# A change to a kernel

A Trainium2 kernel in raw Bass. Each change is traced through the code before it is run; then its result is given, and at the end why.

## The inputs

From the reference program:

~~~python
kernel_name = 'mk_conv_seq_d1_conv_nchw128_1a1f66'
_drawn_inputs = setup_inputs
def setup_inputs(seed: int = 0):
    np.random.seed(seed)
    _w = jnp.asarray
    def _rec_inputs():
        import jax
        import jax.numpy as jnp
        _gk = jax.random.key(seed)
        x = -0.0003957 + 1 * jax.random.normal(jax.random.fold_in(_gk, 1), (32, 128, 56, 56), jnp.float32)
        return x
    x = _rec_inputs()
    def _L0_conv_setup():
        import jax, jax.numpy as jnp
        import numpy as np
        POOL_K = 8
        THRESH = 0.05
        EPS = 1e-05
        def _round_ste(x):
            return x + jax.lax.stop_gradient(jnp.round(x) - x)
        def _quant_act_uint(x, scale, bits):
            n = 2.0 ** bits - 1.0
            return jnp.clip(_round_ste(x / scale), 0.0, n) * scale
        def _quant_weight_per_oc(w, bits):
            n = 2.0 ** (bits - 1) - 1.0
            s = jnp.max(jnp.abs(w), axis=(1, 2, 3), keepdims=True) / n
            return jnp.clip(_round_ste(w / s), -n, n) * s
        def _conv(x, w):
            return jax.lax.conv_general_dilated(x, w, window_strides=(1, 1), padding=((1, 1), (1, 1)), dimension_numbers=('NCHW', 'OIHW', 'NCHW'))
        def _predictor_mask(x):
            B, C, H, W = x.shape
            pooled = x.reshape(B, C, H // POOL_K, POOL_K, W // POOL_K, POOL_K).mean(axis=(3, 5))
            m = pooled >= THRESH
            m = jnp.repeat(jnp.repeat(m, POOL_K, axis=2), POOL_K, axis=3)
            return jax.lax.stop_gradient(m)
        key = jax.random.key(seed)
        k1, k2, k3 = jax.random.split(key, 3)
        x = jax.random.normal(k1, (32, 128, 56, 56), jnp.float32)
        w_high = jax.random.normal(k2, (128, 128, 3, 3), jnp.float32) * 0.05
        w_low = jax.random.normal(k3, (128, 128, 3, 3), jnp.float32) * 0.05
        return {'x': x, 'w_high': w_high, 'w_low': w_low, 'act_scale_high': jnp.float32(0.02), 'act_scale_low': jnp.float32(0.04)}
    _L0_conv_all = _L0_conv_setup()
    _L0_conv_in = {k: v for k, v in _L0_conv_all.items() if k in ('w_high', 'w_low', 'act_scale_high', 'act_scale_low', )}
    del _L0_conv_all
    return {
        "x": x,
        "L0_conv_w_high": _L0_conv_in["w_high"],
        "L0_conv_w_low": _L0_conv_in["w_low"],
        "L0_conv_act_scale_high": _L0_conv_in["act_scale_high"],
        "L0_conv_act_scale_low": _L0_conv_in["act_scale_low"],
    }
def setup_inputs(seed=0):
    import zlib
    import numpy as np
    out = dict(_drawn_inputs(seed))
    spreads = {}
    factors = {}
    for name, (base, spread) in spreads.items():
        noise = np.random.default_rng([zlib.crc32(name.encode()), seed]).standard_normal(out[name].shape)
        drawn = base * np.exp(spread * noise) if base else spread * noise
        out[name] = jnp.asarray(drawn.astype(out[name].dtype))
    for name, factor in factors.items():
        out[name] = (out[name] * factor).astype(out[name].dtype)
    return out
~~~

## The kernel

This version passes the check below.

~~~python
from contextlib import ExitStack
import concourse.bass as bass
from concourse import mybir
ALU = mybir.AluOpType
ACT = mybir.ActivationFunctionType
AX = mybir.AxisListType
F32 = mybir.dt.float32
BF16 = mybir.dt.bfloat16
I16 = mybir.dt.int16
POOL = 8
THRESH = 0.05
EPS = 1e-5
TAPS = 9
BITS = {"h": (8, 8), "l": (4, 4)}
def conv_program(nc, x, w_high, w_low, scale_high, scale_low, y):
    B, C, H, W = x.shape
    OC = w_high.shape[0]
    P = 128
    assert C == P and OC == P and H % POOL == 0 and W % POOL == 0 and B % 2 == 0
    BY, BX = H // POOL, W // POOL
    HW = H * W
    ROWS = POOL
    NB = H // ROWS
    N = ROWS * W
    assert N <= 512
    PITCH = W + 2
    PLANE = (H + 2) * PITCH + 4
    PAIRS = 4
    HALF = 4
    xd = x.rearrange("b c h w -> b c (h w)")
    yd = y.rearrange("b c h w -> b c (h w)")
    with ExitStack() as ctx:
        def sb(name, shape, dt):
            return ctx.enter_context(nc.sbuf_tensor(name, shape, dt))
        def sem(name):
            return ctx.enter_context(nc.semaphore(name))
        psum = ctx.enter_context(nc.psum_tensor("psum", [P, 2 * PAIRS, 512], F32))
        xbuf = [sb(f"xbuf{p}", [P, HW], F32) for p in range(2)]
        ybuf = [sb(f"ybuf{p}", [P, HW], F32) for p in range(2)]
        rounded = {k: sb(f"rounded_{k}", [P, HW], I16) for k in "hl"}
        clipped = {k: sb(f"clipped_{k}", [P, HW], BF16) for k in "hl"}
        plane = {k: [sb(f"plane_{k}{p}", [P, PLANE], BF16) for p in range(2)] for k in "hl"}
        pooled = sb("pooled", [P, BY, BX], F32)
        mask = {k: sb(f"mask_{k}", [P, BY, W], BF16) for k in "hl"}
        wraw = {k: sb(f"wraw_{k}", [P, C, TAPS], F32) for k in "hl"}
        wint = {k: sb(f"wint_{k}", [P, C, TAPS], I16) for k in "hl"}
        wq = {k: sb(f"wq_{k}", [P, TAPS, C], BF16) for k in "hl"}
        wT = {k: sb(f"wT_{k}", [P, TAPS, OC], BF16) for k in "hl"}
        ident = sb("ident", [P, P], BF16)
        act_scale = {k: sb(f"act_scale_{k}", [P, 1], F32) for k in "hl"}
        inv_act = {k: sb(f"inv_act_{k}", [P, 1], F32) for k in "hl"}
        eps_int = {k: sb(f"eps_int_{k}", [P, 1], I16) for k in "hl"}
        q_eps = {k: sb(f"q_eps_{k}", [P, 1], F32) for k in "hl"}
        neg_q_eps = {k: sb(f"neg_q_eps_{k}", [P, 1], F32) for k in "hl"}
        w_scale = {k: sb(f"w_scale_{k}", [P, 1], F32) for k in "hl"}
        w_inv = {k: sb(f"w_inv_{k}", [P, 1], F32) for k in "hl"}
        w_sum = {k: sb(f"w_sum_{k}", [P, 1], F32) for k in "hl"}
        out_scale = {k: sb(f"out_scale_{k}", [P, 1], F32) for k in "hl"}
        bias_part = {k: sb(f"bias_part_{k}", [P, 1], F32) for k in "hl"}
        bias = sb("bias", [P, 1], F32)
        s_scales = sem("scales_loaded")
        s_w = {k: sem(f"w_loaded_{k}") for k in "hl"}
        s_ident = sem("ident_ready")
        s_chain = sem("setup_chain")
        s_setup = sem("setup_done")
        s_wq = {k: sem(f"wq_ready_{k}") for k in "hl"}
        s_wt = {k: sem(f"w_transposed_{k}") for k in "hl"}
        s_wT = {k: sem(f"wT_ready_{k}") for k in "hl"}
        s_x = [sem(f"x_loaded{p}") for p in range(2)]
        s_pooled = sem("x_pooled")
        s_mask = sem("masks_ready")
        s_round = {k: sem(f"rounded_ready_{k}") for k in "hl"}
        s_clip = {k: sem(f"clipped_ready_{k}") for k in "hl"}
        s_plane = {k: sem(f"plane_ready_{k}") for k in "hl"}
        s_high = sem("high_product")
        s_low = sem("low_product")
        s_part = sem("high_scaled")
        s_y = sem("y_ready")
        s_stored = [sem(f"y_stored{p}") for p in range(2)]
        block = ctx.enter_context(nc.Block())
        def inside(k, p):
            return plane[k][p][:, PITCH + 2:PITCH + 2 + H * PITCH].rearrange("p (h w) -> p h w", w=PITCH)[:, :, 0:W]
        def tap(k, p, b, t):
            at = (b * ROWS + t // 3) * PITCH + 1 + t % 3
            return plane[k][p][:, at:at + ROWS * PITCH].rearrange("p (h w) -> p h w", w=PITCH)[:, :, 0:W]
        def first_image(n):
            return isinstance(n, int) and n == 0
        def early(n):
            return isinstance(n, int) and n < 2
        def loaded(i):
            return 16 * i + 16
        def over_images(eng, body):
            body(0, 0, True)
            body(0, 1, True)
            with eng.Fori(1, B // 2 - 1) as i:
                body(i, 0, True)
                body(i, 1, True)
            body(B // 2 - 1, 0, True)
            body(B // 2 - 1, 1, False)
        @block.sync
        def _(sp):
            for k, w in (("h", w_high), ("l", w_low)):
                sp.dma_start(wraw[k][:, :, :].rearrange("p c t -> p (c t)"),
                             w.rearrange("o c a b -> o (c a b)")).then_inc(s_w[k], 16)
            for p in range(2):
                sp.dma_start(xbuf[p][:, :], xd[p, :, :]).then_inc(s_x[p], 16)
            def step(i, p, load):
                n = 2 * i + p
                sp.wait_ge(s_y, n * NB + HALF)
                sp.dma_start(yd[bass.ds(n, 1), :, 0:HALF * N].rearrange("b c n -> (b c) n"),
                             ybuf[p][:, 0:HALF * N]).then_inc(s_stored[p], 16)
                if load:
                    sp.wait_ge(s_pooled, n + 1)
                    sp.wait_ge(s_round["l"], n + 1)
                    sp.dma_start(xbuf[p][:, :], xd[bass.ds(n + 2, 1), :, :].rearrange("b c n -> (b c) n")
                                 ).then_inc(s_x[p], 16)
                sp.wait_ge(s_y, (n + 1) * NB)
                sp.dma_start(yd[bass.ds(n, 1), :, HALF * N:HW].rearrange("b c n -> (b c) n"),
                             ybuf[p][:, HALF * N:HW]).then_inc(s_stored[p], 16)
            with sp.Fori(0, B // 2 - 1) as i:
                step(i, 0, True)
                step(i, 1, True)
            step(B // 2 - 1, 0, False)
            step(B // 2 - 1, 1, False)
            for p in range(2):
                sp.wait_ge(s_stored[p], 32 * (B // 2))
        @block.gpsimd
        def _(pool):
            nc.gpsimd.memset(ident[:, :], 0.0).then_inc(s_ident, 1)
            pool.wait_ge(s_ident, 1)
            nc.gpsimd.affine_select(out=ident[:, :], in_=ident[:, :], compare_op=ALU.not_equal, fill=1.0,
                                    base=0, pattern=[[-1, P]], channel_multiplier=1).then_inc(s_ident, 1)
        @block.tensor
        def _(pe):
            pe.wait_ge(s_ident, 2)
            for n, k in enumerate("hl"):
                pe.wait_ge(s_wq[k], 1)
                for t in range(TAPS):
                    bank = psum[:, 2 * n + t // 8, :].bitcast(BF16)
                    last = nc.tensor.transpose(bank[:, (t % 8) * OC:(t % 8 + 1) * OC], wq[k][:, t, :], ident[:, :])
                last.then_inc(s_wt[k], 1)
            for k in "hl":
                pe.wait_ge(s_wT[k], 2)
            def body(i, p, _):
                n = 2 * i + p
                for b in range(NB):
                    pair = b % PAIRS
                    back = PAIRS if b >= PAIRS else NB - max(c for c in range(NB) if c % PAIRS == pair) + b
                    if b >= PAIRS or not first_image(n):
                        pe.wait_ge(s_y, n * NB + b - back + 1)
                    for k, done in (("h", s_high), ("l", s_low)):
                        if b == 0:
                            pe.wait_ge(s_plane[k], n + 1)
                        for t in range(TAPS):
                            last = nc.tensor.matmul(
                                psum[:, 2 * pair + (k == "l"), 0:N],
                                wT[k][:, t, :], tap(k, p, b, t), start=(t == 0), stop=(t == TAPS - 1))
                        last.then_inc(done, 1)
            over_images(pe, body)
        @block.scalar
        def _(act):
            for k, s in (("h", scale_high), ("l", scale_low)):
                act.dma_start(act_scale[k][:, :], s.to_broadcast([P, 1])).then_inc(s_scales, 16)
            for n, k in enumerate("hl"):
                act.wait_ge(s_wt[k], 1)
                for t0, t1 in ((0, 8), (8, TAPS)):
                    bank = psum[:, 2 * n + t0 // 8, :].bitcast(BF16)
                    nc.scalar.copy(wT[k][:, t0:t1, :], bank[:, 0:(t1 - t0) * OC].rearrange("p (t o) -> p t o", o=OC)
                                   ).then_inc(s_wT[k], 1)
            def quantise(k, i, p):
                act.wait_ge(s_x[p], loaded(i))
                n = 2 * i + p
                if not first_image(n):
                    act.wait_ge(s_clip[k], n)
                nc.scalar.activation(rounded[k][:, :], xbuf[p][:, :], ACT.Relu,
                                     scale=inv_act[k][:, 0:1]).then_inc(s_round[k], 1)
            act.wait_ge(s_setup, 1)
            quantise("h", 0, 0)
            quantise("l", 0, 0)
            def body(i, p, more):
                n = 2 * i + p
                for b in range(NB):
                    if more and b == 1:
                        quantise("h", i + p, 1 - p)
                    if more and b == 3:
                        quantise("l", i + p, 1 - p)
                    if b == 0 and not early(n):
                        act.wait_ge(s_stored[p], 32 * i)
                    act.wait_ge(s_high, n * NB + b + 1)
                    nc.scalar.activation(ybuf[p][:, b * N:(b + 1) * N], psum[:, 2 * (b % PAIRS), 0:N], ACT.Identity,
                                         bias=bias[:, 0:1], scale=out_scale["h"][:, 0:1]).then_inc(s_part, 1)
            over_images(act, body)
        @block.vector
        def _(dve):
            chain = [0]
            def link(ins):
                chain[0] += 1
                ins.then_inc(s_chain, 1)
                dve.wait_ge(s_chain, chain[0])
            dve.wait_ge(s_scales, 32)
            for k in "hl":
                top = 2.0 ** BITS[k][0] - 1.0
                link(nc.vector.reciprocal(inv_act[k][:, :], act_scale[k][:, :]))
                link(nc.vector.tensor_scalar(eps_int[k][:, :], inv_act[k][:, :], EPS, 0.0, ALU.mult, ALU.max))
                link(nc.vector.tensor_scalar(q_eps[k][:, :], eps_int[k][:, :], top, None, ALU.min))
                link(nc.vector.tensor_scalar(neg_q_eps[k][:, :], q_eps[k][:, :], -1.0, None, ALU.mult))
                for p in range(2):
                    link(nc.vector.memset(plane[k][p][:, :], 0.0))
                    link(nc.vector.tensor_scalar(plane[k][p][:, :], plane[k][p][:, :], neg_q_eps[k][:, 0:1], None,
                                                 ALU.add))
            for k in "hl":
                top = 2.0 ** (BITS[k][1] - 1) - 1.0
                dve.wait_ge(s_w[k], 16)
                link(nc.vector.tensor_reduce(w_inv[k][:, :], wraw[k][:, :, :].rearrange("p c t -> p (c t)"), AX.X,
                                             ALU.max, apply_absolute_value=True))
                link(nc.vector.tensor_scalar(w_scale[k][:, :], w_inv[k][:, :], 1.0 / top, None, ALU.mult))
                link(nc.vector.reciprocal(w_inv[k][:, :], w_scale[k][:, :]))
                link(nc.vector.tensor_scalar(wint[k][:, :, :], wraw[k][:, :, :], w_inv[k][:, 0:1], None, ALU.mult))
                nc.vector.tensor_scalar(wq[k][:, :, :].rearrange("p t c -> p c t"), wint[k][:, :, :], top, -top,
                                        ALU.min, ALU.max).then_inc(s_wq[k], 1)
                dve.wait_ge(s_wq[k], 1)
                link(nc.vector.tensor_reduce(w_sum[k][:, :], wq[k][:, :, :].rearrange("p t c -> p (t c)"), AX.X,
                                             ALU.add))
                link(nc.vector.tensor_tensor(out_scale[k][:, :], w_scale[k][:, :], act_scale[k][:, :], ALU.mult))
                link(nc.vector.tensor_tensor(bias_part[k][:, :], w_sum[k][:, :], q_eps[k][:, :], ALU.mult))
                link(nc.vector.tensor_tensor(bias_part[k][:, :], bias_part[k][:, :], out_scale[k][:, :], ALU.mult))
            nc.vector.tensor_tensor(bias[:, :], bias_part["h"][:, :], bias_part["l"][:, :], ALU.add
                                    ).then_inc(s_setup, 1)
            def pool_image(i, p):
                dve.wait_ge(s_x[p], loaded(i))
                nc.vector.tensor_reduce(pooled[:, :, :],
                                        xbuf[p][:, :].rearrange("p (a y b x) -> p a b y x", y=POOL, b=BX, x=POOL),
                                        AX.XY, ALU.add).then_inc(s_pooled, 1)
            def masks(n):
                dve.wait_ge(s_pooled, n + 1)
                for k, op in (("h", ALU.is_ge), ("l", ALU.is_lt)):
                    nc.vector.tensor_scalar(
                        mask[k][:, :, :].rearrange("p a (b x) -> p (a b) x", x=POOL),
                        pooled[:, :, :].rearrange("p a b -> p (a b)").unsqueeze(2).to_broadcast([P, BY * BX, POOL]),
                        1.0 / POOL ** 2, THRESH, ALU.mult, op).then_inc(s_mask, 1)
            def clip(k, n):
                dve.wait_ge(s_round[k], n + 1)
                nc.vector.tensor_scalar(clipped[k][:, :], rounded[k][:, :], 2.0 ** BITS[k][0] - 1.0,
                                        q_eps[k][:, 0:1], ALU.min, ALU.subtract).then_inc(s_clip[k], 1)
            def apply_mask(k, n, p):
                dve.wait_ge(s_clip[k], n + 1)
                dve.wait_ge(s_mask, 2 * (n + 1))
                if not early(n):
                    dve.wait_ge(s_low, (n - 1) * NB)
                nc.vector.tensor_tensor(
                    inside(k, p).rearrange("p (a y) w -> p a y w", y=POOL),
                    clipped[k][:, :].rearrange("p (a y w) -> p a y w", y=POOL, w=W),
                    mask[k][:, :, :].unsqueeze(2).to_broadcast([P, BY, POOL, W]),
                    ALU.mult).then_inc(s_plane[k], 1)
            pool_image(0, 0)
            masks(0)
            for k in "hl":
                clip(k, 0)
                apply_mask(k, 0, 0)
            def body(i, p, more):
                n = 2 * i + p
                for b in range(NB):
                    if more:
                        if b == 0:
                            pool_image(i + p, 1 - p)
                        if b == 1:
                            masks(n + 1)
                        if b == 2:
                            clip("h", n + 1)
                        if b == 3:
                            apply_mask("h", n + 1, 1 - p)
                        if b == 4:
                            clip("l", n + 1)
                        if b == 5:
                            apply_mask("l", n + 1, 1 - p)
                    dve.wait_ge(s_low, n * NB + b + 1)
                    dve.wait_ge(s_part, n * NB + b + 1)
                    part = ybuf[p][:, b * N:(b + 1) * N]
                    nc.vector.scalar_tensor_tensor(part, psum[:, 2 * (b % PAIRS) + 1, 0:N], out_scale["l"][:, 0:1],
                                                   part, ALU.mult, ALU.add).then_inc(s_y, 1)
            over_images(dve, body)
def kernel(x, L0_conv_w_high, L0_conv_w_low, L0_conv_act_scale_high, L0_conv_act_scale_low):
    import numpy as np
    import concourse.bacc as bacc
    from concourse.bass_utils import run_bass_kernel_spmd
    nc = bacc.Bacc("TRN2", target_bir_lowering=False, num_devices=1)
    arrays, args = {}, []
    for name, a in (("x", x), ("w_high", L0_conv_w_high), ("w_low", L0_conv_w_low),
                    ("act_scale_high", L0_conv_act_scale_high), ("act_scale_low", L0_conv_act_scale_low)):
        a = np.ascontiguousarray(a)
        if a.ndim < 2:
            a = a.reshape(1, 1)
        arrays[name] = a
        args.append(nc.dram_tensor(name, a.shape, mybir.dt.from_np(a.dtype), kind="ExternalInput").ap())
    b, _, h, w = arrays["x"].shape
    y = nc.dram_tensor("y", (b, arrays["w_high"].shape[0], h, w), F32, kind="ExternalOutput").ap()
    conv_program(nc, *args, y)
    result = run_bass_kernel_spmd(nc, [arrays], core_ids=[0])
    return result.results[0]["y"]
~~~

## The check

Each version is built for the chip and then run in the instruction-level simulator with its race detector on. The run must end, and the outputs must be finite and agree with the reference within bounds. A version can fail by a data race, a semaphore race, a deadlock, NaN or inf, wrong values, a read of memory that it has not written, or a refusal by the build. The simulator fills memory that was never written with NaN and refuses most reads of bytes that still belong to an earlier tile.

## Change 1, to the kernel above

~~~diff
--- before.py
+++ after.py
@@ -5,7 +5,7 @@
 ACT = mybir.ActivationFunctionType
 AX = mybir.AxisListType
 F32 = mybir.dt.float32
-BF16 = mybir.dt.bfloat16
+F16 = mybir.dt.float16
 I16 = mybir.dt.int16
 POOL = 8
 THRESH = 0.05
@@ -16,17 +16,26 @@
     B, C, H, W = x.shape
     OC = w_high.shape[0]
     P = 128
-    assert C == P and OC == P and H % POOL == 0 and W % POOL == 0 and B % 2 == 0
+    assert C == P and OC == P and H == 56 and W % POOL == 0 and B % 2 == 0 and B >= 6
     BY, BX = H // POOL, W // POOL
     HW = H * W
     ROWS = POOL
-    NB = H // ROWS
     N = ROWS * W
     assert N <= 512
     PITCH = W + 2
     PLANE = (H + 2) * PITCH + 4
     PAIRS = 4
-    HALF = 4
+    BANDS = (("direct", 16), ("winograd", 0), ("direct", 40), ("winograd", 24), ("direct", 48))
+    WINO = [row for kind, row in BANDS if kind == "winograd"]
+    NW = len(WINO)
+    WSTEP = (WINO[1] - WINO[0]) * PITCH
+    UNITS = [(row, j) for kind, row in BANDS for j in ((None,) if kind == "direct" else range(4))]
+    NU = len(UNITS)
+    FIRST_STORE = 24
+    FIRST_APPLY = 4
+    EXTRA = 2 * 3
+    MATS = TAPS + EXTRA
+    BORDERS = 4 * 6
     xd = x.rearrange("b c h w -> b c (h w)")
     yd = y.rearrange("b c h w -> b c (h w)")
     with ExitStack() as ctx:
@@ -37,52 +46,78 @@
         psum = ctx.enter_context(nc.psum_tensor("psum", [P, 2 * PAIRS, 512], F32))
         xbuf = [sb(f"xbuf{p}", [P, HW], F32) for p in range(2)]
         ybuf = [sb(f"ybuf{p}", [P, HW], F32) for p in range(2)]
+        half_sum = sb("half_sum", [P, BY, POOL // 2 * W], F32)
         rounded = {k: sb(f"rounded_{k}", [P, HW], I16) for k in "hl"}
-        clipped = {k: sb(f"clipped_{k}", [P, HW], BF16) for k in "hl"}
-        plane = {k: [sb(f"plane_{k}{p}", [P, PLANE], BF16) for p in range(2)] for k in "hl"}
+        clipped = {k: sb(f"clipped_{k}", [P, HW], F16) for k in "hl"}
+        plane = {k: [sb(f"plane_{k}{p}", [P, PLANE], F16) for p in range(2)] for k in "hl"}
+        v03 = {k: [sb(f"v03_{k}{p}", [P, NW, (2 * ROWS + 1) * PITCH + 4], F16) for p in range(2)] for k in "hl"}
+        v1 = {k: [sb(f"v1_{k}{p}", [P, NW, ROWS * PITCH + 4], F16) for p in range(2)] for k in "hl"}
+        v2 = {k: [sb(f"v2_{k}{p}", [P, NW, ROWS * PITCH + 4], F16) for p in range(2)] for k in "hl"}
         pooled = sb("pooled", [P, BY, BX], F32)
-        mask = {k: sb(f"mask_{k}", [P, BY, W], BF16) for k in "hl"}
+        mask = {k: sb(f"mask_{k}", [P, BY, W], F16) for k in "hl"}
+        parts = [sb(f"parts{w}", [P, 4, N], F32) for w in range(NW)]
+        sums = [sb(f"sums{w}", [P, 2, N], F32) for w in range(NW)]
+        PART_AT = (0, 2, 3, 1)
         wraw = {k: sb(f"wraw_{k}", [P, C, TAPS], F32) for k in "hl"}
         wint = {k: sb(f"wint_{k}", [P, C, TAPS], I16) for k in "hl"}
-        wq = {k: sb(f"wq_{k}", [P, TAPS, C], BF16) for k in "hl"}
-        wT = {k: sb(f"wT_{k}", [P, TAPS, OC], BF16) for k in "hl"}
-        ident = sb("ident", [P, P], BF16)
+        wq = {k: sb(f"wq_{k}", [P, MATS, C], F16) for k in "hl"}
+        g02 = {k: sb(f"g02_{k}", [P, 3, C], F16) for k in "hl"}
+        half_g1 = {k: sb(f"half_g1_{k}", [P, 3, C], F16) for k in "hl"}
+        wT = {k: sb(f"wT_{k}", [P, MATS, OC], F16) for k in "hl"}
+        ident = sb("ident", [P, P], F16)
+        zero = sb("zero", [P, 1], F16)
         act_scale = {k: sb(f"act_scale_{k}", [P, 1], F32) for k in "hl"}
         inv_act = {k: sb(f"inv_act_{k}", [P, 1], F32) for k in "hl"}
         eps_int = {k: sb(f"eps_int_{k}", [P, 1], I16) for k in "hl"}
         q_eps = {k: sb(f"q_eps_{k}", [P, 1], F32) for k in "hl"}
         neg_q_eps = {k: sb(f"neg_q_eps_{k}", [P, 1], F32) for k in "hl"}
+        w_max = {k: sb(f"w_max_{k}", [P, 1], F32) for k in "hl"}
         w_scale = {k: sb(f"w_scale_{k}", [P, 1], F32) for k in "hl"}
         w_inv = {k: sb(f"w_inv_{k}", [P, 1], F32) for k in "hl"}
         w_sum = {k: sb(f"w_sum_{k}", [P, 1], F32) for k in "hl"}
         out_scale = {k: sb(f"out_scale_{k}", [P, 1], F32) for k in "hl"}
+        neg_out_scale = {k: sb(f"neg_out_scale_{k}", [P, 1], F32) for k in "hl"}
         bias_part = {k: sb(f"bias_part_{k}", [P, 1], F32) for k in "hl"}
         bias = sb("bias", [P, 1], F32)
         s_scales = sem("scales_loaded")
         s_w = {k: sem(f"w_loaded_{k}") for k in "hl"}
         s_ident = sem("ident_ready")
         s_chain = sem("setup_chain")
-        s_setup = sem("setup_done")
+        s_act = sem("act_scales_ready")
+        s_border = sem("borders_ready")
+        s_out_scales = sem("out_scales_ready")
         s_wq = {k: sem(f"wq_ready_{k}") for k in "hl"}
         s_wt = {k: sem(f"w_transposed_{k}") for k in "hl"}
         s_wT = {k: sem(f"wT_ready_{k}") for k in "hl"}
         s_x = [sem(f"x_loaded{p}") for p in range(2)]
+        s_half = sem("half_sums_ready")
         s_pooled = sem("x_pooled")
         s_mask = sem("masks_ready")
         s_round = {k: sem(f"rounded_ready_{k}") for k in "hl"}
         s_clip = {k: sem(f"clipped_ready_{k}") for k in "hl"}
         s_plane = {k: sem(f"plane_ready_{k}") for k in "hl"}
+        s_v = {k: sem(f"v_ready_{k}") for k in "hl"}
         s_high = sem("high_product")
         s_low = sem("low_product")
         s_part = sem("high_scaled")
-        s_y = sem("y_ready")
+        s_both = sem("both_scaled")
+        s_sums = sem("sums_ready")
+        s_merged = sem("band_merged")
         s_stored = [sem(f"y_stored{p}") for p in range(2)]
         block = ctx.enter_context(nc.Block())
-        def inside(k, p):
-            return plane[k][p][:, PITCH + 2:PITCH + 2 + H * PITCH].rearrange("p (h w) -> p h w", w=PITCH)[:, :, 0:W]
-        def tap(k, p, b, t):
-            at = (b * ROWS + t // 3) * PITCH + 1 + t % 3
-            return plane[k][p][:, at:at + ROWS * PITCH].rearrange("p (h w) -> p h w", w=PITCH)[:, :, 0:W]
+        def rows(buf, at, count, step=1):
+            return buf[:, at:at + count * step * PITCH].rearrange("p (h s w) -> p h s w", s=step, w=PITCH)[:, :, 0, 0:W]
+        def moving(k, p, row, j, t):
+            if j is None:
+                return rows(plane[k][p], (row + t // 3) * PITCH + 1 + t % 3, ROWS)
+            w = WINO.index(row)
+            if j in (1, 2):
+                return rows((v1, v2)[j - 1][k][p][:, w, :], 1 + t, ROWS)
+            return rows(v03[k][p][:, w, :], (j // 3) * PITCH + 1 + t, ROWS, 2)
+        def stationary(k, j, t):
+            if j is None:
+                return wT[k][:, t, :]
+            return wT[k][:, {0: 0, 1: TAPS, 2: TAPS + 3, 3: 6}[j] + t, :]
         def first_image(n):
             return isinstance(n, int) and n == 0
         def early(n):
@@ -90,83 +125,139 @@
         def loaded(i):
             return 16 * i + 16
         def over_images(eng, body):
-            body(0, 0, True)
-            body(0, 1, True)
+            body(0, 0, 2)
+            body(0, 1, 2)
             with eng.Fori(1, B // 2 - 1) as i:
-                body(i, 0, True)
-                body(i, 1, True)
-            body(B // 2 - 1, 0, True)
-            body(B // 2 - 1, 1, False)
+                body(i, 0, 2)
+                body(i, 1, 2)
+            body(B // 2 - 1, 0, 1)
+            body(B // 2 - 1, 1, 0)
         @block.sync
         def _(sp):
-            for k, w in (("h", w_high), ("l", w_low)):
-                sp.dma_start(wraw[k][:, :, :].rearrange("p c t -> p (c t)"),
-                             w.rearrange("o c a b -> o (c a b)")).then_inc(s_w[k], 16)
-            for p in range(2):
-                sp.dma_start(xbuf[p][:, :], xd[p, :, :]).then_inc(s_x[p], 16)
-            def step(i, p, load):
-                n = 2 * i + p
-                sp.wait_ge(s_y, n * NB + HALF)
-                sp.dma_start(yd[bass.ds(n, 1), :, 0:HALF * N].rearrange("b c n -> (b c) n"),
-                             ybuf[p][:, 0:HALF * N]).then_inc(s_stored[p], 16)
-                if load:
-                    sp.wait_ge(s_pooled, n + 1)
+            sp.dma_start(wraw["h"][:, :, :].rearrange("p c t -> p (c t)"),
+                         w_high.rearrange("o c a b -> o (c a b)")).then_inc(s_w["h"], 16)
+            sp.dma_start(xbuf[0][:, :], xd[0, :, :]).then_inc(s_x[0], 16)
+            sp.dma_start(wraw["l"][:, :, :].rearrange("p c t -> p (c t)"),
+                         w_low.rearrange("o c a b -> o (c a b)")).then_inc(s_w["l"], 16)
+            sp.dma_start(xbuf[1][:, :], xd[1, :, :]).then_inc(s_x[1], 16)
+            def step(i, p, after):
+                n = 2 * i + p
+                cut = FIRST_STORE * W
+                all_units, all_bands = n * NU + NU, n * NW + NW
+                if not isinstance(i, int):
+                    all_units, all_bands = sp.snap(all_units), sp.snap(all_bands)
+                sp.wait_ge(s_merged, n * NW + 1)
+                sp.dma_start(yd[bass.ds(n, 1), :, 0:cut].rearrange("b c n -> (b c) n"),
+                             ybuf[p][:, 0:cut]).then_inc(s_stored[p], 16)
+                if after == 2:
+                    sp.wait_ge(s_half, n + 1)
                     sp.wait_ge(s_round["l"], n + 1)
                     sp.dma_start(xbuf[p][:, :], xd[bass.ds(n + 2, 1), :, :].rearrange("b c n -> (b c) n")
                                  ).then_inc(s_x[p], 16)
-                sp.wait_ge(s_y, (n + 1) * NB)
-                sp.dma_start(yd[bass.ds(n, 1), :, HALF * N:HW].rearrange("b c n -> (b c) n"),
-                             ybuf[p][:, HALF * N:HW]).then_inc(s_stored[p], 16)
+                sp.wait_ge(s_merged, all_bands)
+                sp.wait_ge(s_both, all_units)
+                sp.dma_start(yd[bass.ds(n, 1), :, cut:HW].rearrange("b c n -> (b c) n"),
+                             ybuf[p][:, cut:HW]).then_inc(s_stored[p], 16)
             with sp.Fori(0, B // 2 - 1) as i:
-                step(i, 0, True)
-                step(i, 1, True)
-            step(B // 2 - 1, 0, False)
-            step(B // 2 - 1, 1, False)
+                step(i, 0, 2)
+                step(i, 1, 2)
+            step(B // 2 - 1, 0, 1)
+            step(B // 2 - 1, 1, 0)
             for p in range(2):
                 sp.wait_ge(s_stored[p], 32 * (B // 2))
         @block.gpsimd
         def _(pool):
+            nc.gpsimd.memset(zero[:, :], 0.0).then_inc(s_ident, 1)
             nc.gpsimd.memset(ident[:, :], 0.0).then_inc(s_ident, 1)
-            pool.wait_ge(s_ident, 1)
+            pool.wait_ge(s_ident, 2)
             nc.gpsimd.affine_select(out=ident[:, :], in_=ident[:, :], compare_op=ALU.not_equal, fill=1.0,
                                     base=0, pattern=[[-1, P]], channel_multiplier=1).then_inc(s_ident, 1)
+            pool.wait_ge(s_act, 1)
+            for k in "hl":
+                for p in range(2):
+                    top = plane[k][p][:, 0:PITCH + 2]
+                    sides = plane[k][p][:, 2 * PITCH:(H + 1) * PITCH].rearrange("p (h w) -> p h w", w=PITCH)[:, :, 0:2]
+                    bottom = plane[k][p][:, (H + 1) * PITCH:PLANE]
+                    for part in (top, sides, bottom):
+                        shape = list(part.shape)
+                        src = zero[:, :].to_broadcast(shape) if len(shape) == 2 else \
+                            zero[:, :].unsqueeze(2).to_broadcast(shape)
+                        nc.gpsimd.tensor_scalar(part, src, neg_q_eps[k][:, 0:1], None, ALU.add
+                                                ).then_inc(s_border, 1)
+                    for buf, at in ((v03, 2 * ROWS * PITCH), (v2, ROWS * PITCH)):
+                        nc.gpsimd.memset(buf[k][p][:, :, at:at + 2], 0.0).then_inc(s_border, 1)
+                    closing = v1[k][p][:, :, ROWS * PITCH:ROWS * PITCH + 2]
+                    nc.gpsimd.tensor_scalar(closing, zero[:, :].unsqueeze(2).to_broadcast(list(closing.shape)),
+                                            neg_q_eps[k][:, 0:1], 2.0, ALU.add, ALU.mult).then_inc(s_border, 1)
+            def half_sums(i, p):
+                n = 2 * i + p
+                pool.wait_ge(s_x[p], loaded(i))
+                if not first_image(n):
+                    pool.wait_ge(s_pooled, n)
+                halves = xbuf[p][:, :].rearrange("p (a y w) -> p a y w", a=BY, y=2)
+                nc.gpsimd.tensor_tensor(half_sum[:, :, :], halves[:, :, 0, :], halves[:, :, 1, :], ALU.add
+                                        ).then_inc(s_half, 1)
+            def merge(n, p, w):
+                last_unit = UNITS.index((WINO[w], 3))
+                part = parts[w]
+                pool.wait_ge(s_both, n * NU + last_unit + 1)
+                if not first_image(n):
+                    pool.wait_ge(s_merged, (n - 1) * NW + w + 1)
+                for e, op in enumerate((ALU.add, ALU.subtract)):
+                    nc.gpsimd.tensor_tensor(sums[w][:, e, :], part[:, PART_AT[1], :], part[:, PART_AT[2], :], op
+                                            ).then_inc(s_sums, 1)
+                pool.wait_ge(s_sums, 2 * (n * NW + w + 1))
+                out = ybuf[p][:, WINO[w] * W:(WINO[w] + 2 * ROWS) * W]
+                nc.gpsimd.tensor_tensor(out.rearrange("p (h e w) -> p e h w", e=2, w=W),
+                                        part[:, 0:2, :].rearrange("p e (h w) -> p e h w", w=W),
+                                        sums[w][:, :, :].rearrange("p e (h w) -> p e h w", w=W), ALU.add
+                                        ).then_inc(s_merged, 1)
+            half_sums(0, 0)
+            half_sums(0, 1)
+            def body(i, p, after):
+                n = 2 * i + p
+                if not early(n):
+                    pool.wait_ge(s_stored[p], 32 * i)
+                merge(n, p, 0)
+                if after == 2:
+                    half_sums(i + 1, p)
+                merge(n, p, 1)
+            over_images(pool, body)
         @block.tensor
         def _(pe):
-            pe.wait_ge(s_ident, 2)
+            pe.wait_ge(s_ident, 3)
             for n, k in enumerate("hl"):
-                pe.wait_ge(s_wq[k], 1)
-                for t in range(TAPS):
-                    bank = psum[:, 2 * n + t // 8, :].bitcast(BF16)
+                pe.wait_ge(s_wq[k], 4)
+                for t in range(MATS):
+                    bank = psum[:, 2 * n + t // 8, :].bitcast(F16)
                     last = nc.tensor.transpose(bank[:, (t % 8) * OC:(t % 8 + 1) * OC], wq[k][:, t, :], ident[:, :])
-                last.then_inc(s_wt[k], 1)
+                    if t == 7 or t == MATS - 1:
+                        last.then_inc(s_wt[k], 1)
             for k in "hl":
                 pe.wait_ge(s_wT[k], 2)
+            pe.wait_ge(s_border, BORDERS)
             def body(i, p, _):
                 n = 2 * i + p
-                for b in range(NB):
-                    pair = b % PAIRS
-                    back = PAIRS if b >= PAIRS else NB - max(c for c in range(NB) if c % PAIRS == pair) + b
-                    if b >= PAIRS or not first_image(n):
-                        pe.wait_ge(s_y, n * NB + b - back + 1)
+                for u, (row, j) in enumerate(UNITS):
+                    pair = u % PAIRS
+                    back = PAIRS if u >= PAIRS else NU - max(c for c in range(NU) if c % PAIRS == pair) + u
+                    if u >= PAIRS or not first_image(n):
+                        pe.wait_ge(s_both, n * NU + u - back + 1)
                     for k, done in (("h", s_high), ("l", s_low)):
-                        if b == 0:
-                            pe.wait_ge(s_plane[k], n + 1)
-                        for t in range(TAPS):
-                            last = nc.tensor.matmul(
-                                psum[:, 2 * pair + (k == "l"), 0:N],
-                                wT[k][:, t, :], tap(k, p, b, t), start=(t == 0), stop=(t == TAPS - 1))
+                        if u == 0:
+                            pe.wait_ge(s_plane[k], 2 * n + 2)
+                        if j == 0 and row == WINO[0]:
+                            pe.wait_ge(s_v[k], 3 * n + 3)
+                        count = TAPS if j is None else 3
+                        for t in range(count):
+                            last = nc.tensor.matmul(psum[:, 2 * pair + (k == "l"), 0:N], stationary(k, j, t),
+                                                    moving(k, p, row, j, t), start=(t == 0), stop=(t == count - 1))
                         last.then_inc(done, 1)
             over_images(pe, body)
         @block.scalar
         def _(act):
             for k, s in (("h", scale_high), ("l", scale_low)):
                 act.dma_start(act_scale[k][:, :], s.to_broadcast([P, 1])).then_inc(s_scales, 16)
-            for n, k in enumerate("hl"):
-                act.wait_ge(s_wt[k], 1)
-                for t0, t1 in ((0, 8), (8, TAPS)):
-                    bank = psum[:, 2 * n + t0 // 8, :].bitcast(BF16)
-                    nc.scalar.copy(wT[k][:, t0:t1, :], bank[:, 0:(t1 - t0) * OC].rearrange("p (t o) -> p t o", o=OC)
-                                   ).then_inc(s_wT[k], 1)
             def quantise(k, i, p):
                 act.wait_ge(s_x[p], loaded(i))
                 n = 2 * i + p
@@ -174,21 +265,33 @@
                     act.wait_ge(s_clip[k], n)
                 nc.scalar.activation(rounded[k][:, :], xbuf[p][:, :], ACT.Relu,
                                      scale=inv_act[k][:, 0:1]).then_inc(s_round[k], 1)
-            act.wait_ge(s_setup, 1)
+            act.wait_ge(s_act, 1)
             quantise("h", 0, 0)
             quantise("l", 0, 0)
-            def body(i, p, more):
-                n = 2 * i + p
-                for b in range(NB):
-                    if more and b == 1:
+            for n, k in enumerate("hl"):
+                for m, (t0, t1) in enumerate(((0, 8), (8, MATS))):
+                    act.wait_ge(s_wt[k], m + 1)
+                    bank = psum[:, 2 * n + m, :].bitcast(F16)
+                    nc.scalar.copy(wT[k][:, t0:t1, :], bank[:, 0:(t1 - t0) * OC].rearrange("p (t o) -> p t o", o=OC)
+                                   ).then_inc(s_wT[k], 1)
+            act.wait_ge(s_out_scales, 1)
+            def body(i, p, after):
+                n = 2 * i + p
+                for u, (row, j) in enumerate(UNITS):
+                    if after and u == 0:
                         quantise("h", i + p, 1 - p)
-                    if more and b == 3:
+                    if after and u == 5:
                         quantise("l", i + p, 1 - p)
-                    if b == 0 and not early(n):
+                    if u == 0 and not early(n):
                         act.wait_ge(s_stored[p], 32 * i)
-                    act.wait_ge(s_high, n * NB + b + 1)
-                    nc.scalar.activation(ybuf[p][:, b * N:(b + 1) * N], psum[:, 2 * (b % PAIRS), 0:N], ACT.Identity,
-                                         bias=bias[:, 0:1], scale=out_scale["h"][:, 0:1]).then_inc(s_part, 1)
+                    if j == 0 and not first_image(n):
+                        act.wait_ge(s_merged, (n - 1) * NW + WINO.index(row) + 1)
+                    dst = ybuf[p][:, row * W:row * W + N] if j is None else parts[WINO.index(row)][:, PART_AT[j], :]
+                    act.wait_ge(s_high, n * NU + u + 1)
+                    nc.scalar.activation(dst, psum[:, 2 * (u % PAIRS), 0:N], ACT.Identity,
+                                         bias=0.0 if j in (1, 2) else bias[:, 0:1],
+                                         scale=(neg_out_scale if j == 3 else out_scale)["h"][:, 0:1]
+                                         ).then_inc(s_part, 1)
             over_images(act, body)
         @block.vector
         def _(dve):
@@ -203,33 +306,41 @@
                 link(nc.vector.reciprocal(inv_act[k][:, :], act_scale[k][:, :]))
                 link(nc.vector.tensor_scalar(eps_int[k][:, :], inv_act[k][:, :], EPS, 0.0, ALU.mult, ALU.max))
                 link(nc.vector.tensor_scalar(q_eps[k][:, :], eps_int[k][:, :], top, None, ALU.min))
-                link(nc.vector.tensor_scalar(neg_q_eps[k][:, :], q_eps[k][:, :], -1.0, None, ALU.mult))
-                for p in range(2):
-                    link(nc.vector.memset(plane[k][p][:, :], 0.0))
-                    link(nc.vector.tensor_scalar(plane[k][p][:, :], plane[k][p][:, :], neg_q_eps[k][:, 0:1], None,
-                                                 ALU.add))
-            for k in "hl":
+                last = nc.vector.tensor_scalar(neg_q_eps[k][:, :], q_eps[k][:, :], -1.0, None, ALU.mult)
+                if k == "h":
+                    link(last)
+                else:
+                    last.then_inc(s_act, 1)
+            def quantise_weights(k):
                 top = 2.0 ** (BITS[k][1] - 1) - 1.0
                 dve.wait_ge(s_w[k], 16)
-                link(nc.vector.tensor_reduce(w_inv[k][:, :], wraw[k][:, :, :].rearrange("p c t -> p (c t)"), AX.X,
+                link(nc.vector.tensor_reduce(w_max[k][:, :], wraw[k][:, :, :].rearrange("p c t -> p (c t)"), AX.X,
                                              ALU.max, apply_absolute_value=True))
-                link(nc.vector.tensor_scalar(w_scale[k][:, :], w_inv[k][:, :], 1.0 / top, None, ALU.mult))
+                link(nc.vector.tensor_scalar(w_scale[k][:, :], w_max[k][:, :], 1.0 / top, None, ALU.mult))
                 link(nc.vector.reciprocal(w_inv[k][:, :], w_scale[k][:, :]))
                 link(nc.vector.tensor_scalar(wint[k][:, :, :], wraw[k][:, :, :], w_inv[k][:, 0:1], None, ALU.mult))
-                nc.vector.tensor_scalar(wq[k][:, :, :].rearrange("p t c -> p c t"), wint[k][:, :, :], top, -top,
+                nc.vector.tensor_scalar(wq[k][:, 0:TAPS, :].rearrange("p t c -> p c t"), wint[k][:, :, :], top, -top,
                                         ALU.min, ALU.max).then_inc(s_wq[k], 1)
                 dve.wait_ge(s_wq[k], 1)
-                link(nc.vector.tensor_reduce(w_sum[k][:, :], wq[k][:, :, :].rearrange("p t c -> p (t c)"), AX.X,
+                nc.vector.tensor_tensor(g02[k][:, :, :], wq[k][:, 0:3, :], wq[k][:, 6:9, :], ALU.add
+                                        ).then_inc(s_chain, 1)
+                chain[0] += 1
+                link(nc.vector.tensor_scalar(half_g1[k][:, :, :], wq[k][:, 3:6, :], 0.5, None, ALU.mult))
+                for m, op in enumerate((ALU.add, ALU.subtract)):
+                    at = TAPS + 3 * m
+                    nc.vector.scalar_tensor_tensor(wq[k][:, at:at + 3, :], g02[k][:, :, :], 0.5, half_g1[k][:, :, :],
+                                                   ALU.mult, op).then_inc(s_wq[k], 1)
+                link(nc.vector.tensor_reduce(w_sum[k][:, :], wq[k][:, 0:TAPS, :].rearrange("p t c -> p (t c)"), AX.X,
                                              ALU.add))
                 link(nc.vector.tensor_tensor(out_scale[k][:, :], w_scale[k][:, :], act_scale[k][:, :], ALU.mult))
+                link(nc.vector.tensor_scalar(neg_out_scale[k][:, :], out_scale[k][:, :], -1.0, None, ALU.mult))
                 link(nc.vector.tensor_tensor(bias_part[k][:, :], w_sum[k][:, :], q_eps[k][:, :], ALU.mult))
-                link(nc.vector.tensor_tensor(bias_part[k][:, :], bias_part[k][:, :], out_scale[k][:, :], ALU.mult))
-            nc.vector.tensor_tensor(bias[:, :], bias_part["h"][:, :], bias_part["l"][:, :], ALU.add
-                                    ).then_inc(s_setup, 1)
-            def pool_image(i, p):
-                dve.wait_ge(s_x[p], loaded(i))
+                nc.vector.tensor_tensor(bias_part[k][:, :], bias_part[k][:, :], out_scale[k][:, :], ALU.mult
+                                        ).then_inc(s_wq[k], 1)
+            def pool_image(n):
+                dve.wait_ge(s_half, n + 1)
                 nc.vector.tensor_reduce(pooled[:, :, :],
-                                        xbuf[p][:, :].rearrange("p (a y b x) -> p a b y x", y=POOL, b=BX, x=POOL),
+                                        half_sum[:, :, :].rearrange("p a (y b x) -> p a b y x", b=BX, x=POOL),
                                         AX.XY, ALU.add).then_inc(s_pooled, 1)
             def masks(n):
                 dve.wait_ge(s_pooled, n + 1)
@@ -242,42 +353,89 @@
                 dve.wait_ge(s_round[k], n + 1)
                 nc.vector.tensor_scalar(clipped[k][:, :], rounded[k][:, :], 2.0 ** BITS[k][0] - 1.0,
                                         q_eps[k][:, 0:1], ALU.min, ALU.subtract).then_inc(s_clip[k], 1)
-            def apply_mask(k, n, p):
-                dve.wait_ge(s_clip[k], n + 1)
-                dve.wait_ge(s_mask, 2 * (n + 1))
-                if not early(n):
-                    dve.wait_ge(s_low, (n - 1) * NB)
+            def apply_mask(k, n, p, part):
+                a0, a1 = ((0, FIRST_APPLY), (FIRST_APPLY, BY))[part]
+                if part == 0:
+                    dve.wait_ge(s_clip[k], n + 1)
+                    dve.wait_ge(s_mask, 2 * n + 2)
+                    if not early(n):
+                        dve.wait_ge(s_low, (n - 1) * NU)
+                inside = rows(plane[k][p], PITCH + 2 + a0 * POOL * PITCH, (a1 - a0) * POOL)
                 nc.vector.tensor_tensor(
-                    inside(k, p).rearrange("p (a y) w -> p a y w", y=POOL),
-                    clipped[k][:, :].rearrange("p (a y w) -> p a y w", y=POOL, w=W),
-                    mask[k][:, :, :].unsqueeze(2).to_broadcast([P, BY, POOL, W]),
+                    inside.rearrange("p (a y) w -> p a y w", y=POOL),
+                    clipped[k][:, a0 * POOL * W:a1 * POOL * W].rearrange("p (a y w) -> p a y w", y=POOL, w=W),
+                    mask[k][:, a0:a1, :].unsqueeze(2).to_broadcast([P, a1 - a0, POOL, W]),
                     ALU.mult).then_inc(s_plane[k], 1)
-            pool_image(0, 0)
+            def transform(k, n, p, which):
+                if which == 0:
+                    dve.wait_ge(s_plane[k], 2 * n + 2)
+                def source(r, count, step):
+                    flat = plane[k][p][:, :]
+                    at = (WINO[0] + r) * PITCH
+                    if step == 1:
+                        return bass.AP(flat.tensor, flat.offset + at, [list(flat.ap[0]), [WSTEP, NW], [1, count * PITCH]])
+                    return bass.AP(flat.tensor, flat.offset + at,
+                                   [list(flat.ap[0]), [WSTEP, NW], [step * PITCH, count], [1, PITCH]])
+                if which == 0:
+                    nc.vector.tensor_tensor(v03[k][p][:, :, 0:2 * ROWS * PITCH], source(0, 2 * ROWS, 1),
+                                            source(2, 2 * ROWS, 1), ALU.subtract).then_inc(s_v[k], 1)
+                else:
+                    dst, op = ((v1, ALU.add), (v2, ALU.subtract))[which - 1]
+                    nc.vector.tensor_tensor(
+                        dst[k][p][:, :, 0:ROWS * PITCH].rearrange("p b (h w) -> p b h w", w=PITCH),
+                        source(2, ROWS, 2), source(1, ROWS, 2), op).then_inc(s_v[k], 1)
+            quantise_weights("h")
+            pool_image(0)
             masks(0)
             for k in "hl":
                 clip(k, 0)
-                apply_mask(k, 0, 0)
-            def body(i, p, more):
-                n = 2 * i + p
-                for b in range(NB):
-                    if more:
-                        if b == 0:
-                            pool_image(i + p, 1 - p)
-                        if b == 1:
-                            masks(n + 1)
-                        if b == 2:
-                            clip("h", n + 1)
-                        if b == 3:
-                            apply_mask("h", n + 1, 1 - p)
-                        if b == 4:
-                            clip("l", n + 1)
-                        if b == 5:
-                            apply_mask("l", n + 1, 1 - p)
-                    dve.wait_ge(s_low, n * NB + b + 1)
-                    dve.wait_ge(s_part, n * NB + b + 1)
-                    part = ybuf[p][:, b * N:(b + 1) * N]
-                    nc.vector.scalar_tensor_tensor(part, psum[:, 2 * (b % PAIRS) + 1, 0:N], out_scale["l"][:, 0:1],
-                                                   part, ALU.mult, ALU.add).then_inc(s_y, 1)
+            for k in "hl":
+                for part in range(2):
+                    apply_mask(k, 0, 0, part)
+                if k == "h":
+                    quantise_weights("l")
+                    dve.wait_ge(s_wq["l"], 4)
+                    nc.vector.tensor_tensor(bias[:, :], bias_part["h"][:, :], bias_part["l"][:, :], ALU.add
+                                            ).then_inc(s_out_scales, 1)
+            for k in "hl":
+                if k == "h":
+                    dve.wait_ge(s_border, BORDERS)
+                for which in range(3):
+                    transform(k, 0, 0, which)
+            def ahead(u, m, q):
+                if u == 0:
+                    pool_image(m)
+                    masks(m)
+                if u == 1:
+                    clip("h", m)
+                if u == 3:
+                    apply_mask("h", m, q, 0)
+                if u == 5:
+                    apply_mask("h", m, q, 1)
+                    transform("h", m, q, 0)
+                if u == 6:
+                    transform("h", m, q, 1)
+                if u == 7:
+                    transform("h", m, q, 2)
+                if u == 8:
+                    clip("l", m)
+                if u == 9:
+                    apply_mask("l", m, q, 0)
+                if u == 10:
+                    apply_mask("l", m, q, 1)
+                    for which in range(3):
+                        transform("l", m, q, which)
+            def body(i, p, after):
+                n = 2 * i + p
+                for u, (row, j) in enumerate(UNITS):
+                    if after:
+                        ahead(u, n + 1, 1 - p)
+                    dve.wait_ge(s_low, n * NU + u + 1)
+                    dve.wait_ge(s_part, n * NU + u + 1)
+                    part = ybuf[p][:, row * W:row * W + N] if j is None else parts[WINO.index(row)][:, PART_AT[j], :]
+                    nc.vector.scalar_tensor_tensor(part, psum[:, 2 * (u % PAIRS) + 1, 0:N],
+                                                   (neg_out_scale if j == 3 else out_scale)["l"][:, 0:1],
+                                                   part, ALU.mult, ALU.add).then_inc(s_both, 1)
             over_images(dve, body)
 def kernel(x, L0_conv_w_high, L0_conv_w_low, L0_conv_act_scale_high, L0_conv_act_scale_low):
     import numpy as np
~~~

### Trace

1. Hunks in order.
- The dtype becomes F16. `BANDS` gives two 16-row Winograd bands (rows 0 and 24) and three direct bands (16, 40, 48), so NU = 11 and NW = 2.
- New buffers: `half_sum`, `v03`, `v1`, `v2`, `parts`, `sums`, `g02`, `half_g1`, `zero`, `w_max`, `neg_out_scale`. `wq` and `wT` grow to 15 matrices.
- New semaphores: `s_act`, `s_border`, `s_out_scales`, `s_half`, `s_v`, `s_both`, `s_sums`, `s_merged`. `s_y` and `s_setup` go.
- `inside` and `tap` become `rows`, `moving` and `stationary`.
- SP: DMA order, cut at row 24, waits on `s_merged`, `s_half`, `s_both`.
- Pool: borders, half sums, merges. PE: 15 transposes, units. ACT: quantise before the weight copies, per-unit destinations.
- DVE: split setup, two-part `apply_mask`, `transform`, per-unit combine.

2. Space. In bytes per partition: x and y buffers 50176, half_sum 6272, rounded and clipped 25088, planes 4*6736 = 26944, v03 15840, v1 and v2 14976, pooled and masks 1764, parts 14336, sums 7168, wraw 9216, wint 4608, wq and wT 15360, g02 and half_g1 3072, ident 256, and under 1 KiB of small ones. The total is about 196000, below the roughly 208 KiB that the Trainium skill's SBUF page gives as usable.

3. Does the algebra hold? v03 holds P[r]-P[r+2]: even r gives d0-d2, odd r gives d1-d3. v1 = d2+d1 and v2 = d2-d1. The stationary sets are g0, 0.5(g0+g2)+0.5g1, 0.5(g0+g2)-0.5g1, and g2. The outputs should be m0+m1+m2 and m1-m2-m3. `PART_AT = (0, 2, 3, 1)` puts m0 in slot 0 and m3 in slot 1, the latter scaled by `neg_out_scale` for both h and l. Bias enters only for j 0 and 3, one per output row. `sums` is m1+m2 and m1-m2. Matches. Values reach 510 and weights 190.5 in half steps, both exact in fp16.

4. Borders. Top covers plane 0..59, sides cover columns 0 and 1 of rows 2..56, bottom covers 3306..3367, and the data lie at columns 2..57 of rows 1..56. Every element is written, with no overlap against DVE's bytes. Increments: 6 per (k, p), 24 in all = `BORDERS`. Largest reads: v03 with j=3, t=2 reads 61+812+55 = 928, the first closing element, value 0. v1 with t=2 reads 3+406+55 = 464, its closing element, -2q. v2 likewise, 0. The slice ends 989 and 467 fit 990 and 468. No unwritten byte is read.

5. Transform sources: w=1 starts at plane row 24 and reaches row 41. `WSTEP` = 24*58, and all later steps stay inside one partition's row of 3368 elements. The partition comes from dim 0 only, as the SBUF page requires. The first transforms follow `dve.wait_ge(s_border, BORDERS)` and `s_plane >= 2n+2`.

6. PSUM. Transposes use banks 0,1 and 2,3, with 8*128 fp16 filling 2 KiB. `s_wt` rises after t=7 and t=14, and ACT copies bank m after m+1, so PE is already in another bank. The transpose pairs are aligned words. PE then waits for both `s_wT` at 2.
   Reuse in an image n > 0: u=0 waits n*11-2, which is previous unit 8. u=1 waits n*11-1, unit 9. u=2 waits n*11, unit 10. u=3 waits n*11-3, unit 7. For u>=4 the wait is unit u-4. Each is the last user of the pair, and `s_both` follows DVE's wait on `s_part`, so ACT's read has ended too.

7. Weight setup. `s_wq` gets wq, two combined sets, then bias_part: 4. Is g02 complete before use? Its increment is counted by `chain[0] += 1` and the following `link` waits for both. Is bias_part h complete before `bias` reads it? DVE never waits `s_wq["h"]` at 4, but it later waits for its own subsequent completions (`s_pooled`, `s_chain`, `s_wq["l"]` at 4), and VectorE is strict FIFO. That orders the earlier write. neg_q_eps l is read by Pool only after `s_act`.

8. Pool inputs. `zero` and `ident` memsets give 2, awaited before use; PE waits 3. Operands are all SBUF. half_sum adds rows 0-3 to rows 4-7 of each block, and DVE reduces 4 by 8, leaving the 1/64 factor right. Half sum n waits `s_pooled >= n`, so the old contents have been reduced. SP reloads xbuf after `s_half >= n+1` and `s_round["l"] >= n+1`; ACT's earlier h pass finishes first by its FIFO.

9. Parts and outputs. ACT at j=0 waits `s_merged >= (n-1)*2+w+1`, the previous merge of that band. Pool merges w=0 after s_both n*11+5 and w=1 after n*11+10. sums are read at `s_sums >= 2(2n+w+1)`, two increments per merge; the rewrite waits for the previous merge. ybuf reuse: ACT and Pool both wait `s_stored[p] >= 32*i`, which means both stores of every earlier image of that parity. The full count leaves no partial DMA completion. The first store (rows 0-23) needs unit 0 and band 0; `s_merged >= 2n+1` carries both, since Pool had waited for unit 4. The second waits 2n+2 and 11n+11.

10. Plane and v reuse: `s_low >= (n-1)*NU` precedes each plane write for image n, covering image n-2. The v writes follow in DVE order. High matmuls precede low ones on PE, whose matmuls complete in order. `s_plane` gains 2 and `s_v` 3 per image, as PE waits.

11. Can it hang? Start: ACT quantises after `s_act`, needing no weights. DVE can therefore clip, mask, then finish weights l. Pool passes borders, half sum 0, then half sum 1 after `s_pooled` 1. In image 0, DVE's `pool_image(1)` needs `s_half` 2, already on its way.
   Middle, n=10: Pool merges band 0, then needs x(12). SP step 10 loads it after that merge, `s_half` 11 and `s_round["l"]` 11, all earlier. It also needs `s_pooled` 12, made at DVE body 10, u=0, from half sum 11 of Pool body 9. Merge of band 1 then follows. ACT of image 11 at u=6 waits for it with no edge back.
   DVE's clip l at u=8 needs ACT's quantise at u=5, which comes earlier. Last: images 28 and 29 fetch half sums 30 and 31; image 30 has after=1 and prepares 31; image 31 prepares nothing. SP ends at 512.

12. Legality: the mixed pointer and immediate scalars in Pool's tensor_scalar, `bias=0.0`, and one PSUM input per DVE operation are all admissible. The different summation order of the pool can flip a mask only within rounding of 0.05, which is improbable.

13. Weighing. No fault was found. The riskiest new access is the PE read of `v03` across row ends into the closing element 928, closed by the Pool memset together with `pe.wait_ge(s_border, BORDERS)`. The remaining doubt is how the detector treats bias_part h and the interleaved border writes. The forecast is a pass.

Verdict before the run: it passes the check (chance of passing: 85 in 100).

### Result

The version passed the check.

## Why change 1 passed

A near version read memory that it had not written, or went out of bounds:

~~~text
RuntimeError: Attempt to read data for sbuf tensor v1_h0 (id: 23) accessed memory that's partially uninitialized
~~~

From that version to this one (the hunks that bear on the fault; 5 others are left out):

~~~diff
--- before.py
+++ after.py
@@ -36,4 +36,5 @@
     EXTRA = 2 * 3
     MATS = TAPS + EXTRA
+    BORDERS = 4 * 6
     xd = x.rearrange("b c h w -> b c (h w)")
     yd = y.rearrange("b c h w -> b c (h w)")
@@ -182,4 +185,9 @@
                         nc.gpsimd.tensor_scalar(part, src, neg_q_eps[k][:, 0:1], None, ALU.add
                                                 ).then_inc(s_border, 1)
+                    for buf, at in ((v03, 2 * ROWS * PITCH), (v2, ROWS * PITCH)):
+                        nc.gpsimd.memset(buf[k][p][:, :, at:at + 2], 0.0).then_inc(s_border, 1)
+                    closing = v1[k][p][:, :, ROWS * PITCH:ROWS * PITCH + 2]
+                    nc.gpsimd.tensor_scalar(closing, zero[:, :].unsqueeze(2).to_broadcast(list(closing.shape)),
+                                            neg_q_eps[k][:, 0:1], 2.0, ALU.add, ALU.mult).then_inc(s_border, 1)
             def half_sums(i, p):
                 n = 2 * i + p
@@ -226,5 +236,5 @@
             for k in "hl":
                 pe.wait_ge(s_wT[k], 2)
-            pe.wait_ge(s_border, 12)
+            pe.wait_ge(s_border, BORDERS)
             def body(i, p, _):
                 n = 2 * i + p
@@ -390,5 +400,5 @@
             for k in "hl":
                 if k == "h":
-                    dve.wait_ge(s_border, 12)
+                    dve.wait_ge(s_border, BORDERS)
                 for which in range(3):
                     transform(k, 0, 0, which)
~~~

The easiest place to break is the last element of the transformed buffers. `transform` writes `v1` elements 0 to 463 per band (`0:ROWS * PITCH`). The j=1 matmul at t=2 starts at 3, and its last row and column reach 3 + 406 + 55 = 464. Pool's `closing` tensor_scalar writes 464 and 465 with twice `neg_q_eps`, the sum of two border values. The memsets write the same place in `v2` (464, 465) and in `v03` (928, 929), where the value is a difference of borders, so 0. All 24 border increments precede PE's reads through `pe.wait_ge(s_border, BORDERS)`.

The near version has neither the memsets nor the `closing` write and waits for 12. Its message names `v1_h0` as partially uninitialized. The reader is likely that t=2 matmul: j=0 tops out at 3 + 812 + 55 = 870 inside `v03`, t=1 of j=1 stops at 463, and `v03` element 928 is only reached later, at j=3. The rule is the simulator's tracking of unwritten bytes, given by the message; the extents come from the code.

Five other hunks differ there and are not printed. Whether any of them would fail is not shown, because the read stopped the run first.

On a chip. No chip run of this version is shown, and a pass in the simulator leaves that open.

The trace in hindsight. The forecast was right. Step 4 decided it: it recounted 928 for `v03`, 464 for `v1` and `v2`, named the closing values and reached 24 increments. Step 13 ranks `v03` as the riskiest, while the near run stopped on `v1_h0`; step 4 covers both. The pass settles, for the simulator and these inputs, step 13's doubts about `bias_part` and the border writes, and step 12's two assumptions on operand legality and on pooling order near the threshold. Step 12 rested on judgement rather than on a quoted rule.

To carry over. When a padded image is replaced by transformed buffers read at shifted offsets, compute the last element of the largest shift and find the write and the wait that cover it, for each buffer separately.
